# A change to a kernel

A Trainium2 kernel in raw Bass. Each change is traced through the code before it is run; then its result is given, and at the end why.

## The inputs

From the reference program:

~~~python
kernel_name = 'mk_gnn_resnorm_d4_gnn_r8_10d1a4'
~~~

The reference program's inputs, by name, type and shape:

~~~text
x: float32 [1250, 512]
src: int32 [21250]
dst: int32 [21250]
edge_attr_512: float32 [21250, 512]
L0_gnn_W1: float32 [512, 512]
L0_gnn_b1: float32 [512]
L0_gnn_W2: float32 [512, 512]
L0_gnn_b2: float32 [512]
L1_gnn_W1: float32 [512, 256]
L1_gnn_b1: float32 [256]
L1_gnn_W2: float32 [256, 512]
L1_gnn_b2: float32 [512]
L2_gnn_W: float32 [512, 512]
L2_gnn_b: float32 [512]
L3_gnn_W1: float32 [512, 512]
L3_gnn_b1: float32 [512]
L3_gnn_W2: float32 [512, 512]
L3_gnn_b2: float32 [512]
L3_gnn_gamma: float32 [512]
L3_gnn_beta: float32 [512]
~~~

## The kernel

This version passes the check below. Parts that the changes do not touch are left out, as marked.

~~~python
from contextlib import ExitStack
import concourse.bass as bass
from concourse import mybir
F32 = mybir.dt.float32
F32R = mybir.dt.float32r
BF16 = mybir.dt.bfloat16
F16 = mybir.dt.float16
I32 = mybir.dt.int32
ALU = mybir.AluOpType
ACT = mybir.ActivationFunctionType
AX = mybir.AxisListType
P = 128
N = 1250
D = 512
DH = 256
E = 21250
KC = D // P
NT = (N + P - 1) // P
TAIL = N - (NT - 1) * P
TPG = 4
GE = P * TPG
NG = (E + GE - 1) // GE
LAST = E - (NG - 1) * GE
LAST_P, LAST_R = divmod(LAST - P * 2, 2)
W = 38
NCODE = NT * W
CH = 418
CS = CH - 2
NCH = 3
CUTS = [(0, CH), (CH, 2 * CS + 2), (2 * CS + 2, N)]
BLOCK_SPAN = 7
BE = 256
NB = GE // BE
EW = 32
RING = 9
# ... lines 36 to 42 stand in the diff
CSTEP = 180
NODE_CUTS = [0] + [CSTEP * (i + 1) - 24 for i in range(6)] + [N]
NCUT = len(NODE_CUTS) - 1
CGROUPS = NG // NCUT
CMAX = max(b - a for a, b in zip(NODE_CUTS, NODE_CUTS[1:]))
# ... lines 48 to 50 left out
assert CS * (NCH - 1) + CH == N and NCODE <= 512 and NG == 2 + NT * HOTS and NG % 2 == 0 and NB * EW * 2 == P and CGROUPS * NCUT == NG
assert BLOCK_SPAN * GE + 1 <= 4096 and BE < LAST < GE and (TPG * 2 + 3) * NG <= 512
def rows(j):
    return P if j < NT - 1 else TAIL
def gnn_kernel(nc, x, src, dst, edge_attr, w01, b01, w02, b02, w11, b11, w12, b12, w2, b2,
               w31, b31, w32, b32, gamma, beta, out, x3_dram):
    with ExitStack() as ctx:
# ... lines 58 to 62 left out
        def at(name, shape, dtype, offset):
            return nc.alloc_sbuf_tensor_at(name, shape, dtype, offset=offset)
        def sb(name, shape, dtype):
            size = 2 if dtype in (BF16, F16) else 4
            n = 1
            for s in shape[1:]:
                n *= s
            return at(name, shape, dtype, place(n * size))
        def sem(name):
            return ctx.enter_context(nc.semaphore(name))
        xn = sb("xn", [P, NT, D], F32)
# ... lines 74 to 78 left out
        w12_s = sb("w12_s", [P, DH // P, D], F32)
        w2_at = cursor[0]
        w2_s = sb("w2_s", [P, KC, D], F32)
        w01_s, w02_s = (at(n, [P, KC, D], F32, r_w + i * KC * D * 4) for i, n in enumerate(("w01_s", "w02_s")))
        w31_s, w32_s = (at(n, [P, KC, D], F32, r_w + i * KC * D * 4) for i, n in enumerate(("w31_s", "w32_s")))
        counts = at("counts", [P, NT, N], F32R, r_c)
        countsT = at("countsT", [P, NT, N], F32R, r_a)
        counts_x = at("counts_x", [P, NT, N], F32, r_c)
        countsT_x = at("countsT_x", [P, NT, N], F32, r_a)
        def f32(ap):
            return ap if ap.dtype == F32 else ap.bitcast(F32)
        def diagonal_of(c):
            main = c[:, :, :].rearrange("p j n -> p (j n)")[:, 0:(NT - 1) * (N + P)].rearrange("p (j r) -> p j r", r=N + P)[:, :, 0:P]
            return main, c[:, NT - 1, (NT - 1) * P:N]
        xT0 = at("xT0", [P, KC, N], F32, r_z)
        u_hi = at("u_hi", [P, NT, D], F32R, r_h)
        a = r_a
        hot_code = at("hot_code", [P, HOTS, TPG, NCODE], BF16, a); a += HOTS * TPG * NCODE * 2
# ... lines 97 to 107 stand in the diff
        a = max(a, r_a + (KC * N * 4 + 2 * CH * 4 + 31) // 32 * 32)
        u_lo = at("u_lo", [P, NT, D], F32R, a)
        h1_hi0 = at("h1_hi0", [P, KC, N], F32R, r_z)
        h1_lo0 = at("h1_lo0", [P, KC, N], F32R, r_a)
        h1_f0 = at("h1_f0", [P, 2, CH], F32, r_a + KC * N * 4)
        w02_hi = at("w02_hi", [P, KC, D], F32R, r_w)
        w02_lo = at("w02_lo", [P, KC, D], F32R, r_w + KC * D * 4)
        row = {}
        for n in ("dst_i", "src_i"):
            row[n] = at("row_" + n, [NG, GE], I32, row_at); row_at += GE * 4
        for n in ("dst", "src"):
            row[n] = at("row_" + n, [NG, GE], F32, row_at); row_at += GE * 4
        base_row = at("base_row", [NG, 1 + NB, P], F32, row_at); row_at += (1 + NB) * P * 4
        assert row_at <= r_a + NT * N * 4
        fixc_dst = at("fixc_dst", [P, N], BF16, r_a)
        fixc_src = at("fixc_src", [P, P], BF16, r_a + 2 * TPG * NCODE * 2)
# ... lines 124 to 149 left out
        assert (XRING + RING_C) * TPG * D <= NT * N and (RING - RING_C) * TPG * D <= NT * N
        fix_hot = at("fix_hot", [P, N], F32, r_c + 2 * TPG * D * 4)
        ident = sb("ident", [P, P], F32)
        b02_b = sb("b02_b", [P, D], F32)
        b11_b = sb("b11_b", [P, DH], F32)
        b12_b = sb("b12_b", [P, D], F32)
        b2_b = sb("b2_b", [P, D], F32)
        cols = sb("cols", [P, 5, KC], F32)
        tabT = sb("tabT", [P, TPG * 2 + 1 + NB, NG], F32)
        relwT = sb("relwT", [P, TPG, NG], F32)
# ... lines 160 to 165 stand in the diff
        h1 = at("h1", [P, KC, CMAX], F32, w2_at + 2 * D * 4)
        assert 2 * D + KC * CMAX <= KC * D
        base_i = sb("base_i", [1, 1 + NB, NG], I32)
        gap = sb("gap", [1, 2 * NG - 1 + NG - BLOCK_SPAN + NCUT - 1], F32)
        flag3 = sb("flag3", [1, 4], F32)
        bad_col = sb("bad_col", [P, 1], F32)
        flag_i = sb("flag_i", [1, 1], I32)
        eps_s = sb("eps_s", [P, 1], F32)
        one_s = sb("one_s", [P, 1], F32)
# ... lines 175 to 177 left out
        stats = sb("stats", [P, 2, 6], F32)
        mv = sb("mv", [P, 2, 2], F32)
        std = sb("std", [P, 2], F32)
        rstd = sb("rstd", [P, 2], F32)
        nmr = sb("nmr", [P, 2], F32)
        deg = sb("deg", [P, 4, NT], F32)
        degt = sb("degt", [P, 4, NT], F32)
        bn_st = sb("bn_st", [P, KC, NCUT, 6], F32)
        bn_mv = sb("bn_mv", [P, KC, 2], F32)
# ... lines 187 to 193 stand in the diff
        bias_loaded = sem("bias_loaded")
        cols_loaded = sem("cols_loaded")
        consts = sem("consts")
        counts_set = sem("counts_set")
        row_pad = sem("row_pad")
        prep = sem("prep")
# ... lines 200 to 206 stand in the diff
        hot_ready, lo_ready, cnt_done, cnt_added = sem("hot_ready"), sem("lo_ready"), sem("cnt_done"), sem("cnt_added")
        fixc_hot, fixc_done, fixc_added = sem("fixc_hot"), sem("fixc_done"), sem("fixc_added")
        diag_added, diag_taken = sem("diag_added"), sem("diag_taken")
        agg_done = [sem(f"agg_done{i}") for i in range(3)]
        agg_evac = [sem(f"agg_evac{i}") for i in range(3)]
# ... lines 212 to 236 left out
        def node_rows(t):
            return t[0:(NT - 1) * P, :].rearrange("(j p) d -> p j d", p=P)
        def w_view(t):
            return t.rearrange("(k p) n -> p k n", p=P)
        def feature_cols(t):
            return t.rearrange("(c p) -> p c", p=P)
        def ea_rows(g):
            return edge_attr[g * GE:(g + 1) * GE, :].rearrange("(b p r) d -> p b (r d)", b=NB, r=2)
        def at_chunk(q):
            return CGROUPS * q + CGROUPS + 3
        def act_lo(g):
            return range(TPG - ACT_LOS[g % HOTS], TPG)
        def halves(i):
# ... lines 250 to 267 stand in the diff
                sp.dma_start(t[:, :], b.partition_broadcast(P)).then_inc(bias_loaded, 16)
            sp.dma_start(w11_s[:, :, :], w_view(w11)).then_inc(w1_loaded, 16)
            sp.dma_start(w12_s[:, :, :], w_view(w12)).then_inc(w1_loaded, 16)
            sp.dma_start(w2_s[:, :, :], w_view(w2)).then_inc(w2_loaded, 16)
            for i, b in enumerate((b31, b32, gamma, beta)):
                sp.dma_start(cols[:, 1 + i, :], feature_cols(b), allow_slow_non_contiguous=True).then_inc(cols_loaded, 16)
            sp.wait_ge(g_ready, NT)
            sp.dma_start(w31_s[:, :, :], w_view(w31)).then_inc(w3_loaded, 16)
            sp.dma_start(w32_s[:, :, :], w_view(w32)).then_inc(w3_loaded, 16)
            sp.wait_ge(agg_done[2], NCH * KC)
            def load(g):
                s = g % RING
                if g >= RING:
                    sp.wait_ge(scat_done, g - RING + 1)
                if g < NG - 1:
                    sp.dma_start(ea[s][:, :, :].rearrange("p (b r) d -> p b (r d)", b=NB), ea_rows(g)).then_inc(ea_loaded[s], 16)
                    return
                e0 = g * GE
                sp.dma_start(ea[s][:, 0:2, :].rearrange("p r d -> p (r d)"),
                             edge_attr[e0:e0 + BE, :].rearrange("(p r) d -> p (r d)", r=2)).then_inc(ea_loaded[s], 16)
                sp.dma_start(ea[s][0:LAST_P, 2:4, :].rearrange("p r d -> p (r d)"),
                             edge_attr[e0 + BE:e0 + BE + 2 * LAST_P, :].rearrange("(p r) d -> p (r d)", r=2)).then_inc(ea_loaded[s], 16)
# ... lines 290 to 292 left out
            for j in range(NT):
                sp.wait_ge(x_ready, 2 * NT + j + 1)
                sp.dma_start(x3_dram[j * P:j * P + rows(j), :], xn[0:rows(j), j, :]).then_inc(x3_stored, 16)
            sp.wait_ge(y_done, 3 * NT)
            for g in range(early, NG):
                load(g)
            for j in range(NT):
                sp.wait_ge(x_ready, 3 * NT + j + 1)
                sp.dma_start(out[j * P:j * P + rows(j), :], xn[0:rows(j), j, :]).then_inc(out_stored, 16)
            sp.wait_ge(x3_stored, 16 * NT)
            sp.wait_ge(out_stored, 16 * NT)
        @block.gpsimd
        def _(pool):
            pool.memset(ident[:, :], 0.0).then_inc(consts, 1)
            pool.wait_ge(consts, 1)
            pool.affine_select(out=ident[:, :], in_=ident[:, :], compare_op=ALU.not_equal, fill=1.0, base=0,
                               pattern=[[-1, P]], channel_multiplier=1).then_inc(consts, 1)
# ... lines 310 to 320 stand in the diff
                if g >= HOTS:
                    pool.wait_ge(cnt_done, g - HOTS + 1)
                for r in range(act_lo(g)[0]):
                    ins = pool.tensor_scalar(hot_lo[:, slot, r, :], iota_n[:, 0:P], src_loT[:, r, g:g + 1], None, ALU.is_equal)
                ins.then_inc(lo_ready, 1)
# ... lines 326 to 328 left out
            pool.tensor_tensor(w02_lo[:, :, :], w02_s[:, :, :], w02_hi[:, :, :].bitcast(F32), ALU.subtract).then_inc(w02_split, 1)
            pool.wait_ge(bias_loaded, 64)
            for j in range(NT):
                pool.tensor_tensor(xn[0:rows(j), j, :], xn[0:rows(j), j, :], b02_b[0:rows(j), :], ALU.add).then_inc(xb_ready[0], 1)
            pool.wait_ge(w11_split, 1)
            pool.tensor_tensor(w11_lo[:, :, :], w11_s[:, :, :], w11_hi[:, :, :].bitcast(F32), ALU.subtract).then_inc(w11_split, 1)
            for j in range(NT):
                pool.wait_ge(g_relu, j + 1)
                pool.tensor_tensor(g_lo[0:rows(j), j, :], g_f[0:rows(j), j % 4, :], g_hi[0:rows(j), j, :].bitcast(F32),
                                   ALU.subtract).then_inc(g_ready, 1)
            for j in range(NT):
                pool.wait_ge(xs_done, j + 1)
                pool.tensor_tensor(xs_lo[0:rows(j), j, :], xs_f[0:rows(j), j % 2, :], xs_hi[0:rows(j), j, :].bitcast(F32),
                                   ALU.subtract).then_inc(xs_ready, 1)
            pool.wait_ge(w2_split, 1)
            pool.tensor_tensor(w2_lo[:, :, :], w2_s[:, :, :], w2_hi[:, :, :].bitcast(F32), ALU.subtract).then_inc(w2_split, 1)
            for j in range(NT):
                pool.tensor_tensor(xn[0:rows(j), j, :], xn[0:rows(j), j, :], b2_b[0:rows(j), :], ALU.add).then_inc(xb_ready[2], 1)
# ... lines 347 to 350 left out
            with pool.If(irregular > 0):
                def fix_load(g, r, attrs):
                    n = g * TPG + r
                    pool.tensor_copy(idx4[:, 0, 0:1], srcT_i[:, r:r + 1, bass.ds(g, 1)].rearrange("p a b -> p (a b)")).then_inc(fix_idx, 1)
                    pool.wait_ge(fix_idx, n + 1)
                    pool.sem_inc(idx_seen, 1)
                    pool.indirect_dma_start(out=xg[:, 0, 0, :], out_offset=None, in_=x3_dram[:, :],
                                            in_offset=bass.IndirectOffsetOnAxis(ap=idx4[:, 0, 0:1], axis=0)).then_inc(fix_x, 16)
# ... lines 359 to 363 left out
                for r in range(TPG):
                    e0 = (NG - 1) * GE + r // 2 * BE
                    fix_load(NG - 1, r, edge_attr[e0 + r % 2:min(e0 + BE, E):2, :])
            def gather(g):
                slot = g % XRING
                for r in range(TPG):
                    if g >= XRING:
                        pool.wait_ge(add_done, TPG * (g - XRING) + r + 1)
                    pool.indirect_dma_start(out=xg[:, slot, r, :], out_offset=None, in_=x3_dram[:, :],
                                            in_offset=bass.IndirectOffsetOnAxis(ap=srcT_i[:, r, g:g + 1], axis=0)).then_inc(xg_loaded[slot][r], 16)
            for g in range(NG):
                gather(g)
        @block.scalar
        def _(act):
            def evac_T(n, j, dst_t):
                act.wait_ge(xT_done, n + 1)
                act.copy(dst_t[:, :, P * j:P * j + rows(j)],
# ... lines 381 to 391 stand in the diff
                if g >= HOTS:
                    act.wait_ge(cnt_done, g - HOTS + 1)
                for i, r in enumerate(act_lo(g)):
                    act.activation(hot_abs[:, slot, i, :], iota_n[:, 0:P], ACT.Abs, bias=src_loT[:, r, g:g + 1], scale=-1.0).then_inc(abs_ready, 1)
                for i, r in enumerate(act_lo(g)):
                    abs_made[0] += 1
                    act.wait_ge(abs_ready, abs_made[0])
                    ins = act.activation(hot_lo[:, slot, r, :], hot_abs[:, slot, i, :], ACT.Relu, bias=one_s[:, 0:1], scale=-1.0)
                ins.then_inc(act_lo_ready, 1)
            def evac_u(j):
                act.wait_ge(u_done, j + 1)
                act.copy(u_hi[0:rows(j), j, :], ps[0:rows(j), 2 + j % 2, :]).then_inc(u_evac, 1)
# ... lines 404 to 411 stand in the diff
                    for cc in range(nc_):
                        act.wait_ge(agg_done[layer], i * nc_ + cc + 1)
                        emit(cc, bass.ds(i * CS, CH))
            act.wait_ge(u_done, NT)
            act.wait_ge(w02_loaded, 16)
            act.copy(w02_hi[:, :, :], w02_s[:, :, :]).then_inc(w02_split, 1)
# ... lines 418 to 421 left out
            act.copy(w11_hi[:, :, :], w11_s[:, :, :]).then_inc(w11_split, 1)
# ... lines 423 to 425 left out
            def norm_and_turn(cT):
                for j in range(NT - 1):
                    sqrt_var(j)
                for t in range(3 * NT):
                    j, q = divmod(t, 3)
                    act.wait_ge(t_done, t + 1)
                    n0, n1 = 4 * P * q, min(4 * P * (q + 1), N)
                    act.copy(cT[0:rows(j), j, n0:n1], ps[0:rows(j), t % 4, 0:n1 - n0]).then_inc(t_evac, 1)
# ... lines 434 to 457 left out
            evac_agg(1, DH // P, lambda cc, n: act.copy(z1T[:, cc, n], ps[:, cc, 0:CH]).then_inc(agg_evac[1], 1))
            act.wait_ge(deg_step, 5)
            act.activation(degt[:, 3, :], degt[:, 2, :], ACT.Sqrt).then_inc(deg_sq, 1)
            def scale_x(j):
# ... lines 462 to 467 left out
                act.activation(xs_hi[0:rows(j), j, :], xn[0:rows(j), j, :], ACT.Copy, scale=deg[0:rows(j), 1, j:j + 1]).then_inc(xs_done, 1)
# ... lines 469 to 475 left out
            act.copy(w2_hi[:, :, :], w2_s[:, :, :]).then_inc(w2_split, 1)
            evac_agg(2, KC, lambda cc, n: act.copy(z2_hi[:, cc, n], ps[:, cc, 0:CH]).then_inc(z2_hi_ready, 1))
# ... lines 478 to 485 left out
            act.copy(hT[:, :, :], x3T[:, :, :]).then_inc(x3_copied, 1)
# ... lines 487 to 489 left out
            def evac_pair(m):
# ... lines 491 to 493 left out
                act.copy(zn[:, m % 2, :], ps[:, 4 + m % 2, :]).then_inc(zn_ready, 1)
# ... lines 495 to 512 left out
            for cc in range(KC):
                ins = act.activation(shift_d[:, cc, :], ident[:, :], ACT.Identity, scale=bn_t[:, 3, cc:cc + 1])
            ins.then_inc(hn_ready, 1)
            def normalise(j):
                act.wait_ge(nmr_ready, j + 1)
                act.activation(xn[0:rows(j), j, :], xn[0:rows(j), j, :], ACT.Identity, bias=nmr[0:rows(j), j % 2:j % 2 + 1],
                               scale=rstd[0:rows(j), j % 2:j % 2 + 1]).then_inc(x_ready, 1)
# ... lines 520 to 523 left out
            normalise(NT - 1)
        @block.vector
        def _(dve):
            steps = [0]
            def step(ins):
# ... lines 529 to 563 stand in the diff
                cut1, cut2 = NG + NG - 1, NG + NG - 1 + NG - BLOCK_SPAN
                dve.tensor_tensor(gap[:, 0:NG], hi_b, lo_b, ALU.subtract)
                dve.tensor_tensor(gap[:, NG:cut1], lo_b[:, 1:NG], hi_b[:, 0:NG - 1], ALU.subtract)
                dve.scalar_tensor_tensor(out=gap[:, cut1:cut2], in0=base[:, BLOCK_SPAN:NG], scalar=float(-W),
                                         in1=base[:, 0:NG - BLOCK_SPAN], op0=ALU.add, op1=ALU.subtract)
                step(dve.tensor_tensor(gap[:, cut2:cut2 + NCUT - 1], lo_b[:, CGROUPS:NG:CGROUPS],
                                       iota_n[0:1, NODE_CUTS[1]:NODE_CUTS[NCUT - 1] + 1:CSTEP], ALU.subtract))
                step(dve.tensor_reduce(flag3[:, 0:1], gap[:, :], AX.X, ALU.min))
            def join_flags():
                dve.wait_ge(bad_turned, 1)
                step(dve.tensor_reduce(flag3[:, 1:2], ps[0:1, 0, 0:P], AX.X, ALU.add))
                step(dve.tensor_scalar(flag3[:, 2:3], flag3[:, 1:2], float(E), None, ALU.is_lt))
# ... lines 576 to 589 stand in the diff
                if g + 2 < NG:
                    code_hots(g + 2)
                dve.wait_ge(cnt_done, g + 1)
                if g:
                    dve.wait_ge(cnt_added, g)
                win = counts[:, :, bass.ds(base, W)]
                dve.tensor_tensor(win, ps[:, 4 + g % HOTS, 0:NCODE].rearrange("p (h w) -> p h w", h=NT), f32(win), ALU.add).then_inc(cnt_added, 1)
            def low_u(j):
                dve.wait_ge(u_evac, j + 1)
# ... lines 599 to 605 stand in the diff
                    low_u(g // HOTS - 1)
                if g == FLAG_AT:
                    edge_windows()
                if g == FLAG_AT + 1:
                    order_flags()
                if g == FLAG_AT + 3:
# ... lines 612 to 614 left out
            def diagonal(c, op, done):
                for d, i in zip(diagonal_of(c), (ident[:, :].unsqueeze(1).to_broadcast([P, NT - 1, P]), ident[:, 0:TAIL])):
                    dve.tensor_tensor(d, f32(d), i, op).then_inc(done, 1)
            def low_h0(c):
                for n in range(NCH * KC):
                    i, cc = divmod(n, KC)
                    nodes = slice(i * CS, i * CS + CH)
                    dve.wait_ge(h1_hi0_ready, n + 1)
                    dve.tensor_scalar(h1_f0[:, n % 2, :], ps[:, cc, 0:CH], cols[:, 0, cc:cc + 1], 0.0, ALU.add, ALU.max).then_inc(h1_f0_ready, 1)
                    dve.wait_ge(h1_f0_ready, n + 1)
                    dve.tensor_tensor(h1_lo0[:, cc, nodes], h1_f0[:, n % 2, :], h1_hi0[:, cc, nodes].bitcast(F32),
                                      ALU.subtract).then_inc(agg_evac[0], 1)
                    if n < NT:
                        ins = dve.tensor_reduce(deg[:, 0, n:n + 1], f32(c[:, n, :]), AX.X, ALU.add)
                    if n == NT - 1:
                        ins.then_inc(deg_step, 1)
            def in_degrees(c, cT):
                dve.tensor_reduce(deg[:, 2, 0:NT - 1], f32(cT[:, 0:NT - 1, :]), AX.X, ALU.add).then_inc(deg_step, 1)
                dve.tensor_reduce(deg[0:TAIL, 2, NT - 1:NT], f32(cT[0:TAIL, NT - 1, :]), AX.X, ALU.add).then_inc(deg_step, 1)
                diagonal(c, ALU.subtract, diag_taken)
            dve.memset(deg[:, :, :], 1.0)
            dve.memset(degt[:, :, :], 1.0).then_inc(deg_set, 1)
            dve.wait_ge(deg_set, 1)
# ... lines 638 to 659 stand in the diff
            with dve.Else():
                low_h0(counts)
            dve.wait_ge(deg_step, 1)
            dve.tensor_scalar(degt[:, 0, :], deg[:, 0, :], -1.0, 1.0, ALU.add, ALU.max).then_inc(deg_step, 1)
            def ln_begin(n, j, y_sum):
                dve.wait_ge(y_done, n + 1)
                y_sum(xn[0:rows(j), j, :], ps[0:rows(j), 4 + n % 2, :]).then_inc(y_read, 1)
                dve.wait_ge(y_read, n + 1)
                dve.bn_stats(stats[0:rows(j), n % 2, :], xn[0:rows(j), j, :]).then_inc(ln_step, 1)
                dve.wait_ge(ln_step, 2 * n + 1)
                dve.bn_aggr(mv[0:P if j < NT - 1 else TAIL, n % 2, :], stats[0:rows(j), n % 2, :]).then_inc(ln_step, 1)
            def ln_finish(n, j):
# ... lines 672 to 674 left out
                dve.tensor_scalar(xn[0:rows(j), j, :], xn[0:rows(j), j, :], mv[0:rows(j), n % 2, 0:1], rstd[0:rows(j), n % 2:n % 2 + 1],
                                  ALU.subtract, ALU.mult).then_inc(x_ready, 1)
# ... lines 677 to 686 left out
            def hidden_in(j):
                dve.wait_ge(x1_hi_ready, j + 1)
                dve.tensor_tensor(x1_lo[:, j % XTILES, :, 0:rows(j)], ps[:, j % 2, :].rearrange("p (c n) -> p c n", c=KC)[:, :, 0:rows(j)],
                                  x1_hi[:, j % XTILES, :, 0:rows(j)].bitcast(F32), ALU.subtract).then_inc(xT_evac, 1)
            def hidden_out(j):
# ... lines 692 to 694 left out
                dve.tensor_tensor(g_f[0:rows(j), j % 4, :], ps[0:rows(j), 2 + j % 2, 0:DH], b11_b[0:rows(j), :], ALU.add).then_inc(g_read, 1)
                dve.wait_ge(xT_done, NT + j + 1)
                dve.scalar_tensor_tensor(out=xn[0:rows(j), j, :], in0=b12_b[0:rows(j), :], scalar=deg[0:rows(j), 0, j:j + 1],
                                         in1=xn[0:rows(j), j, :], op0=ALU.mult, op1=ALU.add).then_inc(xb_ready[1], 1)
# ... lines 699 to 713 left out
            dve.tensor_scalar(degt[:, 2, :], deg[:, 2, :], -1.0, 1.0, ALU.add, ALU.max).then_inc(deg_step, 1)
# ... lines 715 to 717 left out
            with dve.Fori(0, NCH) as i:
                for cc in range(KC):
                    nodes = bass.ds(i * CS, CH)
                    dve.wait_ge(z2_hi_ready, i * KC + cc + 1)
                    dve.tensor_tensor(z2_lo[:, cc, nodes], ps[:, cc, 0:CH], z2_hi[:, cc, nodes].bitcast(F32),
                                      ALU.subtract).then_inc(agg_evac[2], 1)
# ... lines 724 to 729 left out
            with dve.If(irregular > 0):
                with dve.Fori(0, NG) as g:
                    for rr in range(TPG):
# ... lines 733 to 736 left out
                        else:
                            dve.wait_ge(fix_x, g * (16 * TPG) + 16 * (rr + 1))
                            dve.wait_ge(fix_e, g * (16 * TPG) + 16 * (rr + 1))
                        dve.tensor_tensor(xg[:, 0, 0, :], xg[:, 0, 0, :], xg[:, 1, 0, :], ALU.add).then_inc(fix_msg, 1)
                        dve.wait_ge(fix_msg, n * 2 + 1)
                        dve.tensor_scalar(xg[:, 0, 0, :], xg[:, 0, 0, :], 0.0, None, ALU.max)
                        dve.tensor_scalar(fix_hot[:, :], iota_n[:, :],
                                          tabT[:, rr:rr + 1, bass.ds(g, 1)].rearrange("p a b -> p (a b)"), None,
                                          ALU.is_equal).then_inc(fix_msg, 1)
                        for cc in range(KC):
                            dve.wait_ge(fix_done, n * KC + cc + 1)
                            for q, (n0, n1) in enumerate(CUTS):
                                ins = dve.tensor_tensor(x3T[:, cc, n0:n1], ps[:, q, 0:n1 - n0], x3T[:, cc, n0:n1], ALU.add)
                            ins.then_inc(fix_added, 1)
                            dve.wait_ge(fix_added, n * KC + cc + 2)
                dve.memset(base_i[:, 1:1 + NB, :], N - EW).then_inc(win_cleared, 1)
                dve.memset(relwT[:, :, :], -1.0).then_inc(win_cleared, 1)
                dve.wait_ge(win_cleared, 2)
            dve.memset(ones_s[:, :], 1.0).then_inc(ones_set, 1)
            def add_rows(g):
                s, slot = g % RING, g % XRING
                dve.wait_ge(ea_loaded[s], 16 * (g // RING + 1) + 16 * (g == NG - 1))
                for r in range(TPG):
                    dve.wait_ge(xg_loaded[slot][r], 16 * (g // XRING + 1))
                    dve.tensor_tensor(ea[s][:, r, :], ea[s][:, r, :], xg[:, slot, r, :], ALU.add).then_inc(add_done, 1)
                if g >= RING:
                    dve.wait_ge(scat_done, g - RING + 1)
                dve.tensor_tensor(hot_w[:, s, :, :], iota_n[:, 0:EW].unsqueeze(1).to_broadcast([P, TPG, EW]),
                                  relwT[:, :, g:g + 1].to_broadcast([P, TPG, EW]), ALU.is_equal).then_inc(win_ready, 1)
            def add_pair(m):
# ... lines 767 to 769 left out
                for j in range(4):
# ... lines 771 to 773 left out
                    dve.tensor_tensor(win, win, ps[:, 6 + m % 2, :].rearrange("p (c w) -> p c w", c=KC)[:, :, EW * j:EW * j + EW],
                                      ALU.add).then_inc(win_added, 1)
            def add_chunk(q, cc):
                n0, n1 = NODE_CUTS[q], NODE_CUTS[q + 1]
                n = q * KC + cc
                dve.wait_ge(h2_done, n + 1)
                dve.scalar_tensor_tensor(out=hT[:, cc, n0:n1], in0=ps[:, cc % 2, 0:n1 - n0], scalar=cols[:, 2, cc:cc + 1],
                                         in1=hT[:, cc, n0:n1], op0=ALU.add, op1=ALU.add).then_inc(h2_ready, 1)
# ... lines 782 to 801 left out
            dve.tensor_tensor(bn_t[:, 2, :], bn_t[:, 1, :], cols[:, 3, :], ALU.mult).then_inc(bn_calc, 1)
            dve.wait_ge(bn_calc, 2)
            dve.tensor_tensor(bn_t[:, 1, :], bn_mv[:, :, 0:1].rearrange("p c a -> p (c a)"), bn_t[:, 2, :], ALU.mult).then_inc(bn_calc, 1)
            dve.wait_ge(bn_calc, 3)
            dve.tensor_tensor(bn_t[:, 3, :], cols[:, 4, :], bn_t[:, 1, :], ALU.subtract).then_inc(bn_ready, 1)
            dve.tensor_tensor(scale_d[:, :, :], ident[:, :].unsqueeze(1).to_broadcast([P, KC, P]),
                              bn_t[:, 2, :].unsqueeze(2).to_broadcast([P, KC, P]), ALU.mult).then_inc(hn_ready, 1)
            def ln_scale(j):
# ... lines 810 to 815 left out
                dve.scalar_tensor_tensor(out=nmr[0:rows(j), j % 2:j % 2 + 1], in0=mv[0:rows(j), j % 2, 0:1], scalar=-1.0,
                                         in1=rstd[0:rows(j), j % 2:j % 2 + 1], op0=ALU.mult, op1=ALU.mult).then_inc(nmr_ready, 1)
# ... lines 818 to 823 left out
        def _(pe):
            def transpose_x(n, j, src_t, ready):
                ready(j)
                if n >= 2:
                    pe.wait_ge(xT_evac, n - 1)
                for cc in range(KC):
                    ins = pe.transpose(ps[:, n % 2, P * cc:P * cc + rows(j)], src_t[0:rows(j), j, P * cc:P * cc + P],
# ... lines 831 to 848 stand in the diff
                pe.wait_ge(lo_ready, g + 1)
                pe.wait_ge(act_lo_ready, g + 1)
                if g >= HOTS:
                    pe.wait_ge(cnt_added, g - HOTS + 1)
                for r in range(TPG):
                    ins = pe.matmul(ps[:, 4 + slot, 0:NCODE], hot_lo[:, slot, r, :], hot_code[:, slot, r, :],
                                    start=(r == 0), stop=(r == TPG - 1))
                ins.then_inc(cnt_done, 1)
            count_group(0)
# ... lines 858 to 863 stand in the diff
                for k in range(KC):
                    g = HOTS * j + k + 2
                    count_group(g)
                    if g == FLAG_AT + 2:
                        pe.wait_ge(bad_ready, 1)
                        pe.wait_ge(xT_evac, NT)
                        pe.transpose(ps[0:1, 0, 0:P], bad_col[:, :], ident[:, :]).then_inc(bad_turned, 1)
                    ins = pe.matmul(ps[0:rows(j), 2 + j % 2, :], xT0[:, k, P * j:P * j + rows(j)], w01_s[:, k, :],
                                    start=(k == 0), stop=(k == KC - 1))
                ins.then_inc(u_done, 1)
            pe.wait_ge(flag_ready, 1)
# ... lines 875 to 890 stand in the diff
                    for m, (part, j) in enumerate(pairs):
                        if cc == 0 and part is parts[0]:
                            pe.wait_ge(ready, j + 1)
                        ins = pe.matmul(ps[:, cc, 0:CH], part[0:rows(j), j, P * cc:P * cc + P], rhs[0:rows(j), j, n],
                                        start=(m == 0), stop=(m == len(pairs) - 1))
                    ins.then_inc(agg_done[layer], 1)
                def chunks(parts, rhs):
                    with pe.Fori(0, NCH) as i:
                        for cc in range(blocks):
                            pe.wait_ge(agg_evac[layer], i * blocks + cc + 1)
                            job(parts, rhs, cc, bass.ds(i * CS, CH))
# ... lines 902 to 946 left out
            for j in range(NT):
                transpose_x(NT + j, j, xn, lambda j: pe.wait_ge(x_ready, j + 1))
# ... lines 949 to 959 left out
            for j in range(NT):
                project([(z2_hi, w2_hi), (z2_hi, w2_lo), (z2_lo, w2_hi)], KC, j, 2 * NT + j)
                if j >= TLAG:
                    transpose_x(2 * NT + j - TLAG, j - TLAG, xn, lambda j: pe.wait_ge(x_ready, 2 * NT + j + 1))
            for j in range(NT - TLAG, NT):
                transpose_x(2 * NT + j, j, xn, lambda j: pe.wait_ge(x_ready, 2 * NT + j + 1))
# ... lines 966 to 1000 left out
            def pre_chunk(q, f):
                n0, n1 = NODE_CUTS[q], NODE_CUTS[q + 1]
# ... lines 1003 to 1064 left out
~~~

## The check

Each version is built for the chip and then run in the instruction-level simulator with its race detector on. The run must end, and the outputs must be finite and agree with the reference within bounds. A version can fail by a data race, a semaphore race, a deadlock, NaN or inf, wrong values, a read of memory that it has not written, or a refusal by the build. The simulator fills memory that was never written with NaN and refuses most reads of bytes that still belong to an earlier tile.

## Change 1, to the kernel above

~~~diff
--- before.py
+++ after.py
@@ -36,7 +36,9 @@
 RING_C = 3
 HOTS = 4
 XRING = 3
-FLAG_AT = 24
+ROWS_A = 32
+Z_POOL, Z_DVE, Z_ACT = 2, 4, 8
+FLAG_AT = 34
 ACT_LOS = (2, 1, 2, 1)
 NPAIR = NG // 2
 LATE = 9
@@ -97,11 +99,8 @@
         hot_lo = at("hot_lo", [P, HOTS, TPG, P], BF16, a); a += HOTS * TPG * P * 2
         codeT = at("codeT", [P, TPG, NG], F32, a); a += NG * TPG * 4
         src_loT = at("src_loT", [P, TPG, NG], F32, a); a += NG * TPG * 4
-        hiT = at("hiT", [P, TPG, NG], F32, a); a += NG * TPG * 4
         relT = at("relT", [P, TPG, NG], F32, a); a += NG * TPG * 4
         ltT = at("ltT", [P, TPG, NG], F32, a); a += NG * TPG * 4
-        validT = at("validT", [P, TPG, NG], F32, a); a += NG * TPG * 4
-        loT_i = at("loT_i", [P, TPG, NG], I32, a); a += NG * TPG * 4
         hiT_i = at("hiT_i", [P, TPG, NG], I32, a); a += NG * TPG * 4
         row_at = a
         hot_abs = at("hot_abs", [P, HOTS, 2, P], BF16, a); a += HOTS * 2 * P * 2
@@ -160,6 +159,7 @@
         srcT_i = sb("srcT_i", [P, TPG, NG], I32)
         idx4 = sb("idx4", [P, XRING, TPG], I32)
         iota_n = sb("iota_n", [P, N], F16)
+        iota_c = sb("iota_c", [P, NCODE], F16)
         hot_w = at("hot_w", [P, RING, TPG, EW], F32, w11_at)
         assert RING * TPG * EW <= 3 * D and w11_at + 4 * D * 4 <= w2_at
         zn = at("zn", [P, 2, D], F32, w2_at)
@@ -187,7 +187,7 @@
         bn_t = sb("bn_t", [P, 4, KC], F32)
         assert cursor[0] <= nc.sbuf_usable_end, cursor[0] - nc.sbuf_usable_end
         ps = ctx.enter_context(nc.psum_tensor("ps", [P, 8, 512], F32))
-        rows_loaded = sem("rows_loaded")
+        rows_loaded = {n: sem("rows_loaded_" + n) for n in ("dst_i", "src_i")}
         x_loaded = [sem(f"x_loaded{i}") for i in range(4)]
         w01_loaded, w02_loaded = sem("w01_loaded"), sem("w02_loaded")
         w1_loaded, w2_loaded, w3_loaded = sem("w1_loaded"), sem("w2_loaded"), sem("w3_loaded")
@@ -200,7 +200,7 @@
         rows_ready, src_cast = sem("rows_ready"), sem("src_cast")
         bad_ready, bad_turned, flag_ready = sem("bad_ready"), sem("bad_turned"), sem("flag_ready")
         idx_done = sem("idx_done")
-        idx_ready = sem("idx_ready")
+        idx_ready, base_cast = sem("idx_ready"), sem("base_cast")
         xT_done, xT_evac = sem("xT_done"), sem("xT_evac")
         u_done, u_evac, u_ready = sem("u_done"), sem("u_evac"), sem("u_ready")
         abs_ready, act_lo_ready = sem("abs_ready"), sem("act_lo_ready")
@@ -250,18 +250,20 @@
             return 2 * i, 2 * i + 1
         def chunk_ready(q):
             return 4 * min(CGROUPS // 2 * (q + 1), NPAIR)
+        def load_rows(queue, name, t):
+            for a, b in ((0, ROWS_A), (ROWS_A, NG - 1)):
+                queue.dma_start(row[name][a:b, :], t[a * GE:b * GE].rearrange("(g e) -> g e", e=GE)).then_inc(rows_loaded[name], 16)
+            queue.dma_start(row[name][NG - 1:NG, 0:LAST], t[(NG - 1) * GE:E].rearrange("(a e) -> a e", a=1)).then_inc(rows_loaded[name], 16)
         block = ctx.enter_context(nc.Block())
         @block.sync
         def _(sp):
             sp.wait_ge(row_pad, 2)
-            for n, t in (("dst_i", dst), ("src_i", src)):
-                sp.dma_start(row[n][0:NG - 1, :], t[0:(NG - 1) * GE].rearrange("(g e) -> g e", e=GE)).then_inc(rows_loaded, 16)
-                sp.dma_start(row[n][NG - 1:NG, 0:LAST],
-                             t[(NG - 1) * GE:E].rearrange("(a e) -> a e", a=1)).then_inc(rows_loaded, 16)
-            for i in range(3):
+            load_rows(sp, "dst_i", dst)
+            sp.dma_start(xn[:, 0:3, :], node_rows(x)[:, 0:3, :]).then_inc(x_loaded[0], 16)
+            sp.dma_start(w01_s[:, :, :], w_view(w01)).then_inc(w01_loaded, 16)
+            for i in range(1, 3):
                 sp.dma_start(xn[:, 3 * i:3 * i + 3, :], node_rows(x)[:, 3 * i:3 * i + 3, :]).then_inc(x_loaded[i], 16)
             sp.dma_start(xn[0:TAIL, NT - 1, :], x[(NT - 1) * P:N, :]).then_inc(x_loaded[3], 16)
-            sp.dma_start(w01_s[:, :, :], w_view(w01)).then_inc(w01_loaded, 16)
             sp.dma_start(cols[:, 0, :], feature_cols(b01), allow_slow_non_contiguous=True).then_inc(cols_loaded, 16)
             sp.dma_start(w02_s[:, :, :], w_view(w02)).then_inc(w02_loaded, 16)
             for t, b in ((b02_b, b02), (b11_b, b11), (b12_b, b12), (b2_b, b2)):
@@ -310,11 +312,10 @@
             pool.iota(iota_n[:, :], [[1, N]], base=0, channel_multiplier=0, allow_small_or_imprecise_dtypes=True).then_inc(consts, 1)
             pool.memset(eps_s[:, :], EPS).then_inc(consts, 1)
             pool.memset(one_s[:, :], 1.0).then_inc(consts, 1)
-            pool.memset(f32(counts[:, :, :]), 0.0).then_inc(counts_set, 1)
-            pool.wait_ge(counts_set, 1)
-            diag_main, diag_tail = diagonal_of(counts)
-            pool.tensor_copy(f32(diag_main), ident[:, :].unsqueeze(1).to_broadcast([P, NT - 1, P])).then_inc(counts_set, 1)
-            pool.tensor_copy(f32(diag_tail), ident[:, 0:TAIL]).then_inc(counts_set, 1)
+            pool.memset(f32(counts[:, 0:Z_POOL, :]), 0.0).then_inc(counts_set, 1)
+            pool.iota(iota_c[:, :], [[1, NCODE]], base=1, channel_multiplier=0, allow_small_or_imprecise_dtypes=True).then_inc(consts, 1)
+            pool.wait_ge(src_cast, 1)
+            pool.memset(f32(counts[:, Z_ACT:NT, :]), 0.0).then_inc(counts_set, 1)
             pool.wait_ge(idx_ready, 1)
             def lo_hots(g):
                 slot = g % HOTS
@@ -381,11 +382,17 @@
                          ps[:, n % 2, :].rearrange("p (c n) -> p c n", c=KC)[:, :, 0:rows(j)]).then_inc(xT_evac, 1)
             for layer, blocks in enumerate((KC, DH // P, KC)):
                 act.sem_inc(agg_evac[layer], blocks)
-            act.wait_ge(rows_loaded, 64)
-            act.copy(row["src"][:, :], row["src_i"][:, :]).then_inc(src_cast, 1)
-            for j in range(NT):
-                evac_T(j, j, xT0)
+            act.wait_ge(row_pad, 2)
+            load_rows(act, "src_i", src)
             act.wait_ge(consts, 5)
+            zeros = one_s[:, 0:1].to_broadcast([P, N])
+            for j in range(Z_DVE, Z_ACT):
+                ins = act.activation(f32(counts[:, j, :]), zeros, ACT.Copy, scale=0.0)
+            ins.then_inc(counts_set, 1)
+            act.wait_ge(counts_set, 4)
+            diag_main, diag_tail = diagonal_of(counts)
+            act.copy(f32(diag_main), ident[:, :].unsqueeze(1).to_broadcast([P, NT - 1, P])).then_inc(counts_set, 1)
+            act.copy(f32(diag_tail), ident[:, 0:TAIL]).then_inc(counts_set, 1)
             abs_made = [0]
             def act_hots(g):
                 slot = g % HOTS
@@ -404,8 +411,13 @@
             act.wait_ge(idx_ready, 1)
             for g in range(NG):
                 act_hots(g)
-                if g % HOTS == 2 and g > 2:
-                    evac_u(g // HOTS - 1)
+                j, k = divmod(g - 2, HOTS)
+                if g < 2:
+                    evac_T(g, g, xT0)
+                elif k == 1 and j + 2 < NT:
+                    evac_T(j + 2, j + 2, xT0)
+                if k == 0 and j > 0:
+                    evac_u(j - 1)
             evac_u(NT - 1)
             def evac_agg(layer, nc_, emit):
                 with act.Fori(0, NCH) as i:
@@ -529,35 +541,39 @@
                 steps[0] += 1
                 ins.then_inc(prep, 1)
                 dve.wait_ge(prep, steps[0])
-            dve.memset(row["dst_i"][:, :], -1).then_inc(row_pad, 1)
-            dve.memset(row["src_i"][:, :], 0).then_inc(row_pad, 1)
-            dve.wait_ge(rows_loaded, 64)
+            dve.memset(row["dst_i"][ROWS_A:NG, BE:GE], -1).then_inc(row_pad, 1)
+            dve.memset(row["src_i"][ROWS_A:NG, BE:GE], 0).then_inc(row_pad, 1)
+            dve.memset(f32(counts[:, Z_POOL:Z_DVE, :]), 0.0).then_inc(counts_set, 1)
+            dve.wait_ge(rows_loaded["dst_i"], 48)
             step(dve.tensor_copy(row["dst"][:, :], row["dst_i"][:, :]))
             first = row["dst"][:, 0:1].to_broadcast([NG, P])
             dve.tensor_scalar(base_row[:, 0, :], first, float(N - W), 0.0, ALU.min, ALU.max)
             dve.tensor_scalar(base_row[:, 1, :], first, float(N - EW), 0.0, ALU.min, ALU.max)
             dve.tensor_scalar(base_row[:, 2, :], row["dst"][:, BE:BE + 1].to_broadcast([NG, P]), float(N - EW), 0.0,
                               ALU.min, ALU.max).then_inc(rows_ready, 1)
+            dve.wait_ge(rows_loaded["src_i"], 48)
+            dve.tensor_copy(row["src"][:, :], row["src_i"][:, :]).then_inc(src_cast, 1)
             dve.wait_ge(idx_done, 1)
             dve.tensor_copy(srcT_i[:, :, :], ps[:, 5, TPG * NG:2 * TPG * NG].rearrange("p (t g) -> p t g", t=TPG))
             step(dve.tensor_copy(tabT[:, :, :], ps[:, 5, 0:(2 * TPG + 1 + NB) * NG].rearrange("p (t g) -> p t g", g=NG)))
             dstT, base_b, base2_b = tabT[:, 0:TPG, :], tabT[:, 2 * TPG:2 * TPG + 1, :], tabT[:, 2 * TPG + 1:2 * TPG + 1 + NB, :]
-            dve.tensor_scalar(loT_i[:, :, :], srcT_i[:, :, :], P - 1, None, ALU.bitwise_and)
+            srcT = tabT[:, TPG:2 * TPG, :]
             step(dve.tensor_scalar(hiT_i[:, :, :], srcT_i[:, :, :], P.bit_length() - 1, None, ALU.logical_shift_right))
-            dve.tensor_copy(src_loT[:, :, :], loT_i[:, :, :]).then_inc(idx_ready, 1)
-            dve.tensor_copy(base_i[:, :, :], tabT[0:1, 2 * TPG:2 * TPG + 1 + NB, :])
-            dve.tensor_copy(hiT[:, :, :], hiT_i[:, :, :])
-            step(dve.tensor_tensor(relT[:, :, :], dstT, base_b.to_broadcast([P, TPG, NG]), ALU.subtract))
-            step(dve.tensor_scalar(ltT[:, :, :], relT[:, :, :], float(W), None, ALU.is_lt))
-            dve.scalar_tensor_tensor(out=codeT[:, :, :], in0=hiT[:, :, :], scalar=float(W), in1=relT[:, :, :], op0=ALU.mult, op1=ALU.add)
-            step(dve.scalar_tensor_tensor(out=validT[:, :, :], in0=relT[:, :, :], scalar=0.0, in1=ltT[:, :, :], op0=ALU.is_ge, op1=ALU.mult))
-            step(dve.scalar_tensor_tensor(out=codeT[:, :, :], in0=codeT[:, :, :], scalar=1.0, in1=validT[:, :, :], op0=ALU.add, op1=ALU.mult))
-            step(dve.tensor_scalar(codeT[:, :, :], codeT[:, :, :], -1.0, None, ALU.add))
+            dve.scalar_tensor_tensor(out=src_loT[:, :, :], in0=hiT_i[:, :, :], scalar=float(-P), in1=srcT,
+                                     op0=ALU.mult, op1=ALU.add).then_inc(idx_ready, 1)
+            step(dve.scalar_tensor_tensor(out=relT[:, :, :], in0=dstT, scalar=1.0, in1=base_b.to_broadcast([P, TPG, NG]),
+                                          op0=ALU.add, op1=ALU.subtract))
+            step(dve.scalar_tensor_tensor(out=codeT[:, :, :], in0=hiT_i[:, :, :], scalar=float(W), in1=relT[:, :, :],
+                                          op0=ALU.mult, op1=ALU.add))
+            step(dve.scalar_tensor_tensor(out=codeT[:, :, :], in0=relT[:, :, :], scalar=1.0, in1=codeT[:, :, :], op0=ALU.is_ge, op1=ALU.mult))
+            step(dve.scalar_tensor_tensor(out=codeT[:, :, :], in0=relT[:, :, :], scalar=float(W), in1=codeT[:, :, :],
+                                          op0=ALU.is_le, op1=ALU.mult))
             def edge_windows():
                 step(dve.tensor_tensor(relwT[:, :, :].rearrange("p (b r) g -> p b r g", b=NB), dstT.rearrange("p (b r) g -> p b r g", b=NB),
                                        base2_b.unsqueeze(2).to_broadcast([P, NB, 2, NG]), ALU.subtract))
-                step(dve.scalar_tensor_tensor(out=ltT[:, :, :], in0=relwT[:, :, :], scalar=0.0, in1=validT[:, :, :], op0=ALU.is_ge, op1=ALU.mult))
+                step(dve.scalar_tensor_tensor(out=ltT[:, :, :], in0=relwT[:, :, :], scalar=0.0, in1=codeT[:, :, :], op0=ALU.is_ge, op1=ALU.mult))
                 step(dve.scalar_tensor_tensor(out=ltT[:, :, :], in0=relwT[:, :, :], scalar=float(EW), in1=ltT[:, :, :], op0=ALU.is_lt, op1=ALU.mult))
+                step(dve.tensor_scalar(ltT[:, :, :], ltT[:, :, :], 1.0, None, ALU.is_ge))
                 dve.tensor_reduce(bad_col[:, :], ltT[:, :, :].rearrange("p t g -> p (t g)"), AX.X, ALU.add).then_inc(bad_ready, 1)
             def order_flags():
                 lo_b, hi_b, base = (tabT[0:1, 2 * TPG + i, :] for i in (1, 2, 0))
@@ -576,14 +592,13 @@
                 step(dve.scalar_tensor_tensor(out=flag3[:, 3:4], in0=flag3[:, 0:1], scalar=0.0, in1=flag3[:, 2:3],
                                               op0=ALU.is_lt, op1=ALU.max))
                 dve.tensor_copy(flag_i[:, :], flag3[:, 3:4]).then_inc(flag_ready, 1)
-            dve.wait_ge(consts, 5)
-            dve.wait_ge(counts_set, 3)
+            dve.wait_ge(consts, 6)
             def code_hots(g):
                 slot = g % HOTS
                 if g >= HOTS:
                     dve.wait_ge(cnt_done, g - HOTS + 1)
                 for r in range(TPG):
-                    ins = dve.tensor_scalar(hot_code[:, slot, r, :], iota_n[:, 0:NCODE], codeT[:, r, g:g + 1], None, ALU.is_equal)
+                    ins = dve.tensor_scalar(hot_code[:, slot, r, :], iota_c[:, :], codeT[:, r, g:g + 1], None, ALU.is_equal)
                 ins.then_inc(hot_ready, 1)
             def add_counts(g):
                 base = dve.value_load(base_i[0:1, 0, g:g + 1], min_val=0, max_val=N - W)
@@ -599,7 +614,10 @@
                 dve.tensor_tensor(u_lo[0:rows(j), j, :], ps[0:rows(j), 2 + j % 2, :], u_hi[0:rows(j), j, :].bitcast(F32),
                                   ALU.subtract).then_inc(u_ready, 1)
             code_hots(0)
+            dve.tensor_copy(base_i[:, :, :], tabT[0:1, 2 * TPG:2 * TPG + 1 + NB, :]).then_inc(base_cast, 1)
             code_hots(1)
+            dve.wait_ge(base_cast, 1)
+            dve.wait_ge(counts_set, 6)
             for g in range(NG):
                 add_counts(g)
                 if g % HOTS == 2 and g > 2:
@@ -638,22 +656,19 @@
             irregular = dve.value_load(flag_i[0:1, 0:1], min_val=0, max_val=1)
             with dve.If(irregular > 0):
                 dve.memset(counts_x[:, :, :], 0.0).then_inc(counts_set, 1)
-                dve.wait_ge(counts_set, 4)
-                with dve.Fori(0, NG) as g:
-                    for rr in range(TPG):
-                        dve.tensor_scalar(fixc_dst[:, :], iota_n[:, :],
-                                          tabT[:, rr:rr + 1, bass.ds(g, 1)].rearrange("p a b -> p (a b)"), None, ALU.is_equal)
-                        for h in range(NT):
-                            n = (g * TPG + rr) * NT + h
-                            dve.tensor_scalar(fixc_src[:, 0:rows(h)], iota_n[:, P * h:P * h + rows(h)],
-                                              tabT[:, TPG + rr:TPG + rr + 1, bass.ds(g, 1)].rearrange("p a b -> p (a b)"), None,
-                                              ALU.is_equal).then_inc(fixc_hot, 1)
-                            dve.wait_ge(fixc_done, n + 1)
-                            for q, (n0, n1) in enumerate(CUTS):
-                                ins = dve.tensor_tensor(counts_x[0:rows(h), h, n0:n1], ps[0:rows(h), 4 + q, 0:n1 - n0],
-                                                        counts_x[0:rows(h), h, n0:n1], ALU.add)
-                            ins.then_inc(fixc_added, 1)
-                            dve.wait_ge(fixc_added, n + 2)
+                dve.wait_ge(counts_set, 7)
+                ends = tabT[:, 0:2 * TPG, :].rearrange("p t g -> p (t g)")
+                with dve.Fori(0, TPG * NG) as t:
+                    dve.tensor_scalar(fixc_dst[:, :], iota_n[:, :], ends[:, bass.ds(t, 1)], None, ALU.is_equal)
+                    for h in range(NT):
+                        dve.tensor_scalar(fixc_src[:, 0:rows(h)], iota_n[:, P * h:P * h + rows(h)],
+                                          ends[:, bass.ds(t + TPG * NG, 1)], None, ALU.is_equal).then_inc(fixc_hot, 1)
+                        dve.wait_ge(fixc_done, t * NT + h + 1)
+                        for q, (n0, n1) in enumerate(CUTS):
+                            ins = dve.tensor_tensor(counts_x[0:rows(h), h, n0:n1], ps[0:rows(h), 4 + q, 0:n1 - n0],
+                                                    counts_x[0:rows(h), h, n0:n1], ALU.add)
+                        ins.then_inc(fixc_added, 1)
+                        dve.wait_ge(fixc_added, t * NT + h + 2)
                 diagonal(counts_x, ALU.add, diag_added)
                 dve.wait_ge(diag_added, 2)
                 low_h0(counts_x)
@@ -831,18 +846,21 @@
                                        ident[0:rows(j), 0:rows(j)])
                 ins.then_inc(xT_done, 1)
             pe.wait_ge(consts, 2)
-            for j in range(NT):
-                transpose_x(j, j, xn, lambda j: pe.wait_ge(x_loaded[j // 3], 16))
             pe.wait_ge(rows_ready, 1)
-            pe.wait_ge(src_cast, 1)
-            for k, name in enumerate(("dst", "src")):
-                for r in range(TPG):
-                    at_k = (k * TPG + r) * NG
-                    pe.transpose(ps[:, 5, at_k:at_k + NG], row[name][:, r // 2 * BE + r % 2:(r // 2 + 1) * BE:2], ident[0:NG, 0:NG])
+            for r in range(TPG):
+                pe.transpose(ps[:, 5, r * NG:(r + 1) * NG], row["dst"][:, r // 2 * BE + r % 2:(r // 2 + 1) * BE:2], ident[0:NG, 0:NG])
             for i in range(1 + NB):
                 at_k = (2 * TPG + i) * NG
-                ins = pe.transpose(ps[:, 5, at_k:at_k + NG], base_row[:, i, :], ident[0:NG, 0:NG])
+                pe.transpose(ps[:, 5, at_k:at_k + NG], base_row[:, i, :], ident[0:NG, 0:NG])
+            pe.wait_ge(src_cast, 1)
+            for r in range(TPG):
+                at_k = (TPG + r) * NG
+                ins = pe.transpose(ps[:, 5, at_k:at_k + NG], row["src"][:, r // 2 * BE + r % 2:(r // 2 + 1) * BE:2], ident[0:NG, 0:NG])
             ins.then_inc(idx_done, 1)
+            def turn_x(j):
+                transpose_x(j, j, xn, lambda j: pe.wait_ge(x_loaded[j // 3], 16))
+            turn_x(0)
+            turn_x(1)
             def count_group(g):
                 slot = g % HOTS
                 pe.wait_ge(hot_ready, g + 1)
@@ -858,6 +876,8 @@
             count_group(1)
             pe.wait_ge(w01_loaded, 16)
             for j in range(NT):
+                if j + 2 < NT:
+                    turn_x(j + 2)
                 pe.wait_ge(xT_evac, j + 1)
                 if j >= 2:
                     pe.wait_ge(u_ready, j - 1)
@@ -875,16 +895,14 @@
             irregular = pe.value_load(flag_i[0:1, 0:1], min_val=0, max_val=1)
             with pe.If(irregular > 0):
                 pe.sem_inc(fixc_added, 1)
-                with pe.Fori(0, NG) as g:
-                    for r in range(TPG):
-                        for h in range(NT):
-                            n = (g * TPG + r) * NT + h
-                            pe.wait_ge(fixc_hot, n + 1)
-                            pe.wait_ge(fixc_added, n + 1)
-                            for q, (n0, n1) in enumerate(CUTS):
-                                ins = pe.matmul(ps[0:rows(h), 4 + q, 0:n1 - n0], fixc_src[:, 0:rows(h)], fixc_dst[:, n0:n1],
-                                                start=True, stop=True)
-                            ins.then_inc(fixc_done, 1)
+                with pe.Fori(0, TPG * NG) as t:
+                    for h in range(NT):
+                        pe.wait_ge(fixc_hot, t * NT + h + 1)
+                        pe.wait_ge(fixc_added, t * NT + h + 1)
+                        for q, (n0, n1) in enumerate(CUTS):
+                            ins = pe.matmul(ps[0:rows(h), 4 + q, 0:n1 - n0], fixc_src[:, 0:rows(h)], fixc_dst[:, n0:n1],
+                                            start=True, stop=True)
+                        ins.then_inc(fixc_done, 1)
             def aggregate(layer, blocks, high, low, adj_r, adj, ready, adj_ready, adj_x_ready):
                 def job(parts, rhs, cc, n):
                     pairs = [(part, j) for j in range(NT) for part in parts]
~~~

### Trace

1. The diff by hunk.
- Constants: `ROWS_A = 32`, the `Z_*` cuts 2/4/8, `FLAG_AT` 24 to 34.
- Layout in `r_a`: `hiT`, `validT`, `loT_i` go, so `row_at`, `hot_abs` and `u_lo` move. `iota_c` is new.
- Semaphores: `rows_loaded` becomes two, `base_cast` is new.
- SP/ACT: `load_rows` splits the row loads, src going to ACT. x and w01 loads are reordered.
- Zeroing of `counts` is split over Pool, DVE and ACT. The diagonal moves to ACT.
- ACT interleaves `evac_T`, PE interleaves `turn_x`.
- DVE: narrower pads, src cast, new code arithmetic, later `base_i`.
- Irregular path: one loop over `t` replaces `g`, `rr`.

2. Constants: NG = 42, NT = 10, LAST = 21250 - 41*512 = 258, NCODE = 380. The pads cover rows 32..41, columns 256..511, from partition 32. Are all row bytes defined? Loads give rows 0..31, 32..40 and row 41 columns 0..257; row 41 columns 258..511 lie inside the pad. Both issuers execute `wait_ge(row_pad, 2)` before loading, so the overlapping writes are ordered. Each semaphore receives 3*16 = 48, and DVE waits for 48, which means all three DMAs have landed. ACT may issue plain HWDGE loads.

3. Layout offsets from `r_a`: `hot_code` 12160, `hot_lo` to 16256, five 672-byte tables to 19616. `hot_abs` is 19616..21664, exactly the bytes of `row["dst_i"]`. ACT writes `hot_abs` after `idx_ready`, long after DVE's stepped cast read `dst_i`. `u_lo` starts at max(21664, 23360) = 23360 and ends at 43840. It covers the end of `src_i` and the float rows. The float rows' last readers are the PE transposes before `idx_done`, that of `src_i` is DVE's cast before `src_cast`, and the first `low_u` comes at g = 6. `h1_f0` ends at 23344, under `u_lo`. Closed.

4. `iota_c` adds 760 bytes to the allocation, plus any padding. Lines 58-62 and 74-78 are left out, so the total cannot be formed; a small risk of H remains.

5. `counts_set`: Pool tiles 0..1, DVE 2..3, ACT 4..7 (increment on the last of four), Pool 8..9, giving 4. Can ACT's wait of 4 be met by other increments? Only these four can precede it, since the next two are ACT's own, issued behind that wait. Could an earlier ACT write still be pending? The Trainium skill (PSUM page) calls the ScalarE queue strict FIFO, so the last activation's completion covers the earlier three. The diagonals make 6; DVE waits 6 before `add_counts(0)`. The irregular memset makes 7, matching its wait. Every count is exact.

6. ACT zeroing reads `one_s[:, 0:1]` broadcast, times 0.0. `one_s` is the fifth `consts` increment and ACT waits 5. 1.0*0 = 0, finite, and the output is an F32 view in SBUF. `iota_c` is the sixth Pool increment. Could it stand in for the fifth? Completion needs all eight cores and each core takes Pool instructions in turn, so the sixth cannot complete before the fifth. DVE waits 6 before reading `iota_c`.

7. Does the start form a cycle? Pool's second memset needs `src_cast`; that needs the ACT-issued DMAs, which precede every ACT wait on `consts` or `counts_set`, and DVE's pads, which wait on nothing. PE's `idx_done` needs `rows_ready` and `src_cast`. DVE's wait for 6 comes after `idx_ready`, and ACT makes the diagonals before it waits for `idx_ready`. No cycle.

8. PE bank 5: dst at columns 0..167, bases at 336..461, src at 168..335, inside 512. These are transposes with nothing accumulating between them. `idx_done` sits on the last transpose, and matmuls complete in program order. `count_group(1)` also uses bank 5, but needs `hot_ready` 2, after DVE's stepped copy out. Closed.

9. Code arithmetic. `hiT_i` is stepped. `src_loT` = src - 128*hi: for src 1249, hi = 9 and lo = 97. Mixed int32/fp32 streams are converted to FP32, exact here. `relT` = dst + 1 - base. `codeT` = hi*38 + relT, kept when relT >= 1 and relT <= 38. That equals the old code plus 1 inside the window and 0 outside. Range 1..380 matches `iota_c` from base 1, exact in F16; 0 matches none. A padded dst of -1 gives relT = -base <= 0, hence 0. Each dependent operation has `step`.

10. `edge_windows` multiplies by `codeT` in place of a 0/1 mask. Would the sum then be wrong? `step(dve.tensor_scalar(ltT..., 1.0, None, ALU.is_ge))` returns it to 0/1, since a valid code is at least 1. The sum can again equal E.

11. `base_i` is written after `code_hots(0)` with `base_cast`; DVE waits 1 before the first `value_load`. Other engines' reads of it, if any, are in omitted lines.

12. Transpose pipeline. PE: `turn_x(0)`, `turn_x(1)`, groups 0 and 1, then j = 0: `turn_x(2)` waits `xT_evac` 1. ACT: g = 0 evacuates T0, g = 1 T1, g = 3 T2. At g = 4 ACT waits `cnt_done` 1, available from group 0.
Middle, j = 4: `turn_x(6)` waits `xT_evac` 5. T4 was evacuated at ACT g = 11, whose hots needed `cnt_done` 8, i.e. group 7, from block j = 1. ACT evacuates T6 at g = 19, needing `cnt_done` 16 (group 15, block 3). `u_ready` 3 needs `low_u(2)` at DVE g = 14, whose group ran in block 3; ACT `evac_u(2)` is also at g = 14 and needs u from block 2.
Last: `turn_x(9)` in block 7, evacuated at g = 31. Blocks 8 and 9 turn nothing. No circular wait, and banks 0/1 are reused only after tile n-2 is evacuated.

13. Late transposes now overlap Pool's hot loop. Can Pool's `xn += b02_b` overtake a read of `xn`? Pool's `lo_hots(41)` waits `cnt_done` 38, completion of group 37 in block 8. `turn_x(9)` was issued in block 7, and PE completes in order. The reads are finished.

14. Flags: DVE `edge_windows` at 34, `order_flags` at 35; PE turns `bad_col` after group 36, waiting `bad_ready` and `xT_evac` 10. T9's evacuation at ACT g = 31 needs PE only through `turn_x(9)` at the start of block 7, so it arrives. DVE's g = 37 step passes on group 37, issued after that transpose. Lines 612-614 are left out, but `join_flags` itself waits for `bad_turned`. Bank 0 is free by then.

15. Irregular path: `ends` flattens 8*42 columns; t in 0..167 is dst, t + 168 is src of the same (r, g), last index 335. PE and DVE both count t*10 + h + 1, ending at 1680. PE's initial `sem_inc` gives 1, so DVE's wait of n + 2 follows its own increment. Consistent; edge order does not matter to counts.

16. Forecast: no fault follows from the printed lines. The riskiest new access is Pool's update of `xn` against delayed transposes, closed by `pool.wait_ge(cnt_done, g - HOTS + 1)` at g = 41. What remains is the unseen space total and the omitted lines. The version should pass.

Verdict before the run: it passes the check (chance of passing: 87 in 100).

### Result

The version failed with a data race.

~~~text
RaceCondition: Single-core race (core 0)
READ(iota_n_122) without proper synchronization with prior op WRITE(iota_n_122) which is Pool instruction #8, but this READ is only synchronized with Pool instructions through #7.
Prior Instruction I-302 :  PL Iota out=[dt.float16@iota_n_122_set:[[1250, 128], [1, 1250]]] pattern=[[1, 1250]] base=0 channel_multiplier=0  update:S[consts]++1
Current Instruction I-310 :  PL TensorScalarPtr wait:S[idx_ready]>=1 out=[dt.bfloat16@hot_lo_64_set:[[2048, 128], [1, 128]]] in=[dt.float16@iota_n_122_set:[[1250, 128], [1, 128]], dt.float32@src_loT_66_set:[[168, 128], [1, 1]]] op0=AluOpType.is_equal reverse0=False op1=AluOpType.bypass reverse1=False apply_transpose=False is_tensor_scalar_addr=False is_scalar_tensor_tensor=False is_tensor_tensor_scan=False negate_second_output=False 
~~~

## Trying a fix

The message names Pool's `iota_n` write, I-302, as Pool instruction #8. The read, I-310 in `lo_hots`, is synchronized only through #7. It waits on `idx_ready`, and that chain brings Pool no knowledge of its own iota's completion: PE waits only for `consts` 2, DVE's wait for 6 follows the `idx_ready` increment. Before the change, Pool's `pool.wait_ge(counts_set, 1)` waited for its full memset of `counts`, issued after the iota, so it covered the iota too. The change deleted that wait with the diagonal copies. The repair must make Pool see the iota complete before its first hot. A wait for `consts` 6 before `idx_ready` covers every constant once. ACT has its wait for 5 and DVE its wait for 6 before reading their iotas, so no other printed reader needs mending.

~~~diff
--- before.py
+++ after.py
@@ -317,4 +317,5 @@
             pool.wait_ge(src_cast, 1)
             pool.memset(f32(counts[:, Z_ACT:NT, :]), 0.0).then_inc(counts_set, 1)
+            pool.wait_ge(consts, 6)
             pool.wait_ge(idx_ready, 1)
             def lo_hots(g):
~~~

Pool itself issues all six `consts` increments before this wait, so it cannot deadlock, and no increment follows the sixth. The iota is the third of them, so its write is complete before every Pool hot. No space or count changes. What remains is a second fault that this race hid, perhaps in the left-out lines or the space total; the build reached the simulator, which makes the space total an unlikely one. Chance of passing: 88 in 100.

The patched version passed the check.

The pass confirms that Pool's wait for `consts` 6 closes the reported race and that no second fault lay behind it in the simulator; the patched version was not run on a chip. The patch cures the fault. A wait for 3 would already cover `iota_n`, so 6 also orders the two memsets and `iota_c`, which Pool issues before that point anyway. The split zeroing and the moved diagonal stay.

## Why change 1 failed

The rule is that Pool's own program order does not prove to a later Pool instruction that an earlier one has completed; a wait on a semaphore that covers the write does. The deleted wait on a later Pool memset had given that order by accident. On a chip the fault likely does not show: both operands start at partition 0 and span 128 partitions, and the Trainium skill (GPSIMD page) reports stale reads where a different core wrote.

The trace in hindsight. Step 5 counted `counts_set` up to 7 but never asked what the deleted `pool.wait_ge(counts_set, 1)` had ordered besides the diagonal copies. Step 6 checked the `consts` waits of ACT and DVE only. Step 13 cited `lo_hots(41)`, but only for its `cnt_done` wait; no step asked what orders Pool's own reader of `iota_n` behind the iota.

Step 7 walked the very chain that decides the case, but asked only whether it closed a cycle. Followed backwards from `idx_ready`, the chain meets `pe.wait_ge(consts, 2)` and nothing later, so the third increment is uncovered. For g below 4, `lo_hots` has no `cnt_done` wait either. From g = 4 on, `cnt_done` carries DVE's wait for 6.

Step 16 ranked the late `xn` update as the riskiest access and concluded that no fault follows; both judgements fail. The layout bytes in step 3 and the pipeline values in step 12 recount correctly.

To carry over. When a change deletes a wait that an engine makes on its own later instruction, list every earlier write on that engine which the wait also covered, GPSIMD constants included. Then trace the semaphores that remain back to a completion at or after each write.
